# A change to a kernel

A Trainium2 kernel in raw Bass. Each change is traced through the code before it is run; then its result is given, and at the end why.

## The inputs

From the reference program:

~~~python
kernel_name = 'mk_gnn_preln_d2_gnn_r32_1fde11'
~~~

The reference program's inputs, by name, type and shape:

~~~text
x: float32 [50000, 128]
src: int32 [25000]
dst: int32 [25000]
edge_type_4: int32 [25000]
node_type_3: int32 [50000]
L0_gnn_Wk: float32 [3, 128, 128]
L0_gnn_bk: float32 [3, 128]
L0_gnn_Wq: float32 [3, 128, 128]
L0_gnn_bq: float32 [3, 128]
L0_gnn_Wv: float32 [3, 128, 128]
L0_gnn_bv: float32 [3, 128]
L0_gnn_Wa: float32 [3, 128, 128]
L0_gnn_ba: float32 [3, 128]
L0_gnn_rel_pri: float32 [4, 8]
L0_gnn_rel_att: float32 [4, 8, 16, 16]
L0_gnn_rel_msg: float32 [4, 8, 16, 16]
L0_gnn_skip: float32 [3]
L0_gnn_ln_g: float32 [3, 128]
L0_gnn_ln_b: float32 [3, 128]
L1_gnn_W1: float32 [128, 128]
L1_gnn_b1: float32 [128]
L1_gnn_W2: float32 [128, 128]
L1_gnn_b2: float32 [128]
~~~

## The kernel

This version passes the check below. Parts that the changes do not touch are left out, as marked.

~~~python
from contextlib import ExitStack
import concourse.bass as bass
from concourse import mybir
F32 = mybir.dt.float32
BF16 = mybir.dt.bfloat16
FP16 = mybir.dt.float16
I32 = mybir.dt.int32
ALU = mybir.AluOpType
ACT = mybir.ActivationFunctionType
AX = mybir.AxisListType
P = 128
D = 128
N = 50000
E = 25000
TYPES = 3
RELS = 4
HEADS = 8
DK = D // HEADS
ET = -(-E // P)
EP = ET * P
HALF = ET // 2
U = 4
EG = ET // U
NT = -(-N // P)
NP = NT * P
LO = NT
NG = 17
NGROUPS = NT // NG
GN = NG * P
LASTN = N - (NGROUPS - 1) * GN
LASTFULL = LASTN // NG
# ... lines 32 to 38 stand in the diff
NGR = -(-NT // NJ)
SKIP = 100000
RESET = -1.0e38
NB = 14
NC = ET // NB
BH = NB * HEADS
BC = NC * P
HW = 2 * (NB - 1) * HEADS + HEADS
EPS = 1e-5
SPLIT = 3
K9 = TYPES * SPLIT
CW = 129
# ... lines 51 to 56 stand in the diff
                       rel_msg, skip, ln_g, ln_b, W1, b1, W2, b2, out):
    top = ExitStack()
    with top, nc.allow_non_contiguous_dma(reason="small parameter and index lists"):
        def dram(name, shape, dt):
            return nc.dram_tensor(name, shape, dt, kind="Internal").ap()
        xt = dram("xt", [NP, RW], F32)
        xd_rows = dram("xd_rows", [EP, NW], F32)
        ta = dram("ta", [EP + NP, D], F32)
        t1 = dram("t1", [EP + 1, D], F32)
        x1_rows = dram("x1_rows", [EP, D], F32)
        attr = dram("attr", [3, NP], F32)
        type_row = dram("type_row", [ET, 2 * TYPES, P], BF16)
        node_hot = dram("node_hot", [K9, NP], BF16)
        rel_row = dram("rel_row", [ET, RELS, P], BF16)
        keep_row = dram("keep_row", [EP], BF16)
        dst_pad = dram("dst_pad", [EP + P], I32)
        src_pad = dram("src_pad", [EP + P], I32)
        et_pad = dram("et_pad", [EP + P], I32)
        type_pad = dram("type_pad", [NP], I32)
        def sb_in(ctx):
            return lambda name, shape, dt: ctx.enter_context(nc.sbuf_tensor(name, shape, dt))
        def ps_in(ctx):
            return lambda name, shape, dt: ctx.enter_context(nc.psum_tensor(name, shape, dt))
        def sem_in(ctx):
            return lambda name: ctx.enter_context(nc.semaphore(name))
        def phase_sems(prefix=""):
            held = []
            def take(name):
                held.append(nc.alloc_semaphore(prefix + name))
                return held[-1]
            def clear():
                nc.all_engine_barrier()
                nc.clear_and_free_semaphores(held)
                nc.all_engine_barrier()
            return take, clear
        sb, sem = sb_in(top), sem_in(top)
        ident = sb("ident", [P, P], F32)
        identb = sb("identb", [P, P], BF16)
        ends_i = sb("ends_i", [P, ET, 2], I32)
        out_i = sb("out_i", [P, ET], I32)
        kk9 = sb("kk9", [P, K9], F32)
        typ9 = sb("typ9", [K9, 1], F32)
        a3 = sb("a3", [P, TYPES], F32)
        w_kv = sb("w_kv", [P, TYPES, 2, D], F32)
        w_q = sb("w_q", [P, TYPES, D], F32)
        w_a = sb("w_a", [P, TYPES, D], F32)
        rel_kv = sb("rel_kv", [P, 2, RELS, D], F32)
        rel_k, rel_v = rel_kv[:, 0], rel_kv[:, 1]
        w_1 = sb("w_1", [P, D], F32)
        w_2 = sb("w_2", [P, D], F32)
        b1_all = sb("b1_all", [P, D], F32)
        b2_all = sb("b2_all", [P, D], F32)
        rb2_all = sb("rb2_all", [P, D], F32)
        ones3 = sb("ones3", [SPLIT, P], BF16)
        bias3 = sb("bias3", [SPLIT, TYPES * 3 * D], BF16)
        tab9 = sb("tab9", [K9, CW + GW], BF16)
        ats = sb("ats", [P, ET, 2, 3], F32)
        iota3 = sb("iota3", [P, 4], F32)
        count = sb("count", [1, 1], I32)
        def edge_groups(eng, body):
            body(0, True, False)
            with eng.Fori(1, EG - 1) as i:
                body(i, False, False)
            body(EG - 1, False, True)
        def aggregate(st, tmp, mean, var, link):
            nc.vector.tensor_tensor(tmp[:, 0], st[:, :, 1], st[:, :, 4], ALU.add)
            nc.vector.tensor_tensor(tmp[:, 1], st[:, :, 1], st[:, :, 4], ALU.subtract)
            link(nc.vector.tensor_tensor(tmp[:, 2], st[:, :, 2], st[:, :, 5], ALU.add))
            nc.vector.tensor_scalar(mean, tmp[:, 0], 0.5, None, ALU.mult)
            nc.vector.tensor_scalar(tmp[:, 2], tmp[:, 2], 1.0 / D, EPS, ALU.mult, ALU.add)
            link(nc.vector.scalar_tensor_tensor(tmp[:, 1], tmp[:, 1], 0.25, tmp[:, 1], ALU.mult, ALU.mult))
            return nc.vector.tensor_tensor(var, tmp[:, 1], tmp[:, 2], ALU.add)
        turn = {}
        def settle(eng, name):
            if name not in turn:
                turn[name] = sem(f"turn_{name}")
            eng.sem_inc(turn[name], 1)
        def sort_edges():
            with ExitStack() as ctx:
                lb = sb_in(ctx)
# ... lines 137 to 269 left out
        with ExitStack() as ctx:
            lb, lp = sb_in(ctx), ps_in(ctx)
            ls, clear = phase_sems()
            rows = lb("rows", [HALF, 5, 2, P], I32)
# ... lines 274 to 284 left out
            kk_i = lb("kk_i", [P, K9], I32)
            row_i = lb("row_i", [K9, 1], I32)
            rowk = lb("rowk", [K9, 4], F32)
            rowk_i = lb("rowk_i", [K9, 1], I32)
# ... lines 289 to 300 left out
            bias_f = lb("bias_f", [SPLIT, TYPES * 3 * D], F32)
            bias_r = lb("bias_r", [SPLIT, TYPES * 3 * D], F32)
            bias_p = lb("bias_p", [SPLIT, SPLIT, TYPES * 3 * D], BF16)
            tab_f = lb("tab_f", [K9, CW + GW], F32)
            tab_r = lb("tab_r", [K9, CW + GW], F32)
            tab_p = lb("tab_p", [K9, SPLIT, CW + GW], BF16)
            sk9 = lb("sk9", [K9, 1], F32)
# ... lines 308 to 329 left out
            with nc.Block() as block:
                @block.sync
                def _(sp):
                    for k, (pad, at) in enumerate(((dst_pad, 1), (dst_pad, 0), (dst_pad, 2), (src_pad, 1), (et_pad, 1))):
                        sp.dma_start(rows[:, k], pad[at:at + EP].rearrange("(c q r) -> q c r", c=2, q=HALF)).then_inc(rows_in, 16)
# ... lines 335 to 340 left out
                    for k in range(SPLIT):
                        sp.dma_start(node_hot.rearrange("(t k) (p l) -> k p t l", k=SPLIT, p=P)[k], ty_hot[:]).then_inc(stored, 16)
# ... lines 343 to 347 left out
                def _(act):
# ... lines 349 to 358 left out
                    for t in range(TYPES):
                        r9 = slice(SPLIT * t, SPLIT * t + SPLIT)
                        act.dma_start(sk9[r9], skip[t:t + 1].partition_broadcast(SPLIT)).then_inc(sk_in, 16)
                        act.dma_start(tab_f[r9, 0:D], ba[t].partition_broadcast(SPLIT)).then_inc(weights_in, 16)
                        act.dma_start(tab_f[r9, CW:CW + D], ln_g[t].partition_broadcast(SPLIT)).then_inc(weights_in, 16)
                        act.dma_start(tab_f[r9, CW + D:CW + GW], ln_b[t].partition_broadcast(SPLIT)).then_inc(weights_in, 16)
                        at = 2 * D * t
                        act.dma_start(bias_f[:, at:at + D], bk[t].partition_broadcast(SPLIT)).then_inc(weights_in, 16)
                        act.dma_start(bias_f[:, at + D:at + 2 * D], bv[t].partition_broadcast(SPLIT)).then_inc(weights_in, 16)
                        at = 2 * D * TYPES + D * t
                        act.dma_start(bias_f[:, at:at + D], bq[t].partition_broadcast(SPLIT)).then_inc(weights_in, 16)
# ... lines 370 to 381 left out
                def _(pool):
                    pool.memset(rel_k[:], 0.0).then_inc(rel_zero, 1)
                    pool.memset(rel_v[:], 0.0).then_inc(rel_zero, 1)
                    pool.memset(ident[:], 0.0).then_inc(pool_c, 1)
                    pool.memset(identb[:], 0.0).then_inc(pool_c, 1)
                    pool.memset(upper[:], 1.0).then_inc(pool_c, 1)
                    pool.wait_ge(pool_c, 3)
                    for m in (ident, identb):
# ... lines 390 to 394 left out
                    pool.iota(kk_i[:], [[1, TYPES], [0, SPLIT]], base=0, channel_multiplier=0).then_inc(pool_c, 1)
# ... lines 396 to 398 left out
                def _(dve):
# ... lines 400 to 414 left out
                    link(dve.tensor_scalar(rowk_i[:], rowk[:, 0:1], -1.0, 1.0 / SPLIT, ALU.add, ALU.mult))
                    link(dve.tensor_copy(typ9[:], rowk_i[:]))
                    link(dve.scalar_tensor_tensor(rowk[:, 1:2], typ9[:], -float(SPLIT), rowk[:, 0:1], ALU.mult, ALU.add))
                    dve.wait_ge(rows_in, 16 * 5)
                    link(dve.tensor_copy(rowf[:], rows[:]))
# ... lines 420 to 465 left out
                    for f, r, p, o, part in ((bias_f, bias_r, bias_p, bias3, 0), (tab_f, tab_r, tab_p, tab9, 1)):
# ... lines 467 to 472 left out
                        for k in range(SPLIT):
# ... lines 474 to 497 left out
                @block.tensor
                def _(pe):
                    pe.wait_ge(pool_c, 6)
                    pe.wait_ge(flags_ready, 1)
                    for c in range(2):
                        for k, at in enumerate((0, 1, 3, 4)):
                            nc.tensor.transpose(tp[c][:, k], rowf[:, at, c], ident[0:HALF, 0:HALF]).then_inc(tps, 1)
                    def product(g, first, last):
                        for u in range(U):
                            t = g * U + u
                            pe.wait_ge(hots, 4 * t + 4)
                            for s in range(2):
                                m = nc.tensor.matmul(hist[s][:], hot_hi[:, u, s], hot_lo[:, u, s],
                                                     start=first and u == 0, stop=last and u == U - 1)
                            m.then_inc(hists, 1)
                    edge_groups(pe, product)
                    pe.wait_ge(tot_ready, 1)
                    nc.tensor.matmul(offs[:], upper[:], cum[:, LO - 1:LO], start=True, stop=True).then_inc(offs_ready, 1)
            with nc.Block() as block:
                @block.sync
                def _(sp):
                    sp.dma_start(t1[EP:EP + 1], t1d[:]).then_inc(stored, 16)
                    sp.wait_ge(stored, 16 * 10)
            clear()
        def node_groups(eng, body):
            body(0, 0, True, False)
            body(1, 1, True, False)
            with eng.Fori(1, (NGROUPS - 1) // 2) as i:
                body(2 * i, 0, False, False)
                body(2 * i + 1, 1, False, False)
            body(NGROUPS - 1, 0, False, True)
        with ExitStack() as ctx:
            lb = sb_in(ctx)
            ls, clear = phase_sems()
            xr = [lb(f"xr{b}", [P, NG, RW], F32) for b in range(2)]
            ar = [lb(f"ar{b}", [P, 3, NG], F32) for b in range(2)]
            ty = [lb(f"ty{b}", [P, NG], I32) for b in range(2)]
            st = [lb(f"st{b}", [P, NG, 6], F32) for b in range(2)]
            mv = [lb(f"mv{b}", [P, NG], F32) for b in range(2)]
            ve = [lb(f"ve{b}", [P, NG], F32) for b in range(2)]
            mh = lb("mh", [P, NG], F32)
            tmp = lb("tmp", [P, 3, NG], F32)
            am = lb("am", [P, NG, TYPES], F32)
            om = lb("om", [P, NG], F32)
            half_set = ls("half_set")
            loaded = [ls(f"loaded{b}") for b in range(2)]
            written = [ls(f"written{b}") for b in range(2)]
            stats = ls("stats")
            var_ready = ls("var_ready")
            rstd_ready = ls("rstd_ready")
            row_ready = ls("row_ready")
            pad_set = ls("pad_set")
            with nc.Block() as block:
                @block.sync
                def _(sp):
                    def load(g, b, first, last):
                        if not first:
                            sp.wait_ge(written[b], wr(g, b))
                        if not last:
                            sp.dma_start(xr[b][:, :, 0:D], x[bass.ds(g * GN, GN)].rearrange("(p j) d -> p j d", p=P)).then_inc(loaded[b], 16)
                            sp.dma_start(ty[b][:], node_type[bass.ds(g * GN, GN)].rearrange("(p j) -> p j", p=P)).then_inc(loaded[b], 16)
                        else:
                            sp.wait_ge(pad_set, 1)
                            n0 = g * GN
                            n1 = n0 + LASTFULL * NG
                            sp.dma_start(xr[b][0:LASTFULL, :, 0:D], x[n0:n1].rearrange("(p j) d -> p j d", j=NG)).then_inc(loaded[b], 16)
                            sp.dma_start(xr[b][LASTFULL:LASTFULL + 1, 0:LASTREST, 0:D], x[n1:N].rearrange("(p j) d -> p j d", p=1)).then_inc(loaded[b], 16)
                            sp.dma_start(ty[b][0:LASTFULL], node_type[n0:n1].rearrange("(p j) -> p j", j=NG)).then_inc(loaded[b], 16)
                            sp.dma_start(ty[b][LASTFULL:LASTFULL + 1, 0:LASTREST], node_type[n1:N].rearrange("(p j) -> p j", p=1)).then_inc(loaded[b], 16)
                        sp.dma_start(ar[b][:], attr[:, bass.ds(g * GN, GN)].rearrange("k (p j) -> p k j", p=P)).then_inc(loaded[b], 16)
                    def wr(g, b):
                        return (g - b) * 8
                    node_groups(sp, load)
                @block.scalar
                def _(act):
                    def write(g, b, first, last):
                        act.wait_ge(row_ready, g + 1)
                        act.dma_start(xt[bass.ds(g * GN, GN)].rearrange("(p j) w -> p j w", p=P), xr[b][:]).then_inc(written[b], 16)
                    node_groups(act, write)
                    act.wait_ge(written[0], 16 * (NGROUPS // 2 + 1))
# ... lines 578 to 585 stand in the diff
                        pool.tensor_tensor(xr[b][:, :, C_RSTD], ve[b][:], mh[:], ALU.pow).then_inc(rstd_ready, 1)
# ... lines 587 to 592 stand in the diff
                            dve.memset(xr[b][:], 0.0).then_inc(stats, 1)
                            dve.memset(ty[b][:], 0).then_inc(stats, 1)
                            dve.wait_ge(stats, 11 * g + 2)
                            dve.sem_inc(pad_set, 1)
                        s0 = g * 11 + (2 if last else 0)
                        dve.wait_ge(loaded[b], (g - b) * 24 + (16 * 5 if last else 48))
                        for j in range(NG):
                            i = dve.bn_stats(st[b][:, j], xr[b][:, j, 0:D])
                        i.then_inc(stats, 1)
                        dve.wait_ge(stats, s0 + 1)
                        k = [s0 + 1]
                        def link(ins):
                            k[0] += 1
# ... lines 606 to 618 stand in the diff
                        dve.wait_ge(stats, s0 + 7)
                        dve.tensor_scalar(om[:], om[:], -1.0, 1.0, ALU.mult, ALU.add).then_inc(stats, 1)
                        dve.wait_ge(rstd_ready, g + 1)
                        dve.scalar_tensor_tensor(xr[b][:, :, C_NMR], mv[b][:], -1.0, xr[b][:, :, C_RSTD], ALU.mult,
                                                 ALU.mult).then_inc(stats, 1)
                        dve.wait_ge(stats, s0 + 9)
                        dve.tensor_tensor(xr[b][:, :, C_RA], xr[b][:, :, C_RSTD], om[:], ALU.mult).then_inc(stats, 1)
                        dve.tensor_tensor(xr[b][:, :, C_NA], xr[b][:, :, C_NMR], om[:], ALU.mult).then_inc(stats, 1)
                        dve.wait_ge(stats, s0 + 11)
                        dve.sem_inc(row_ready, 1)
                    node_groups(dve, norm)
            clear()
        att_ctx = ExitStack()
        ab = sb_in(att_ctx)
        msg_all = ab("msg_all", [P, EP], F32)
        what = ab("what", [BH, BC], F32)
        att_all = what
        def place_of(s):
            return (s % NB) * NC + s // NB
        with ExitStack() as ctx:
            lb = lambda n, shape, dt: ctx.enter_context(nc.sbuf_tensor(f"att_{n}", shape, dt))
            lp = lambda n, shape, dt: ctx.enter_context(nc.psum_tensor(f"att_{n}", shape, dt))
            ls, clear = phase_sems("att_")
            RX, RM, RN, RO, RB = 6, 4, 6, 5, 6
            xsd = lb("xsd", [P, RX, 2, RW], F32)
            hh = lb("hh", [P, 2, 2, D], F32)
            hm = lb("hm", [P, 2, 2, TYPES, P], F32)
            typesT = lb("typesT", [K9, 4, 2, P], BF16)
            mask_in_t = lb("mask_in_t", [P, RM, 2, TYPES, P], BF16)
            rel_in = lb("rel_in", [P, RM, RELS, P], BF16)
            kvm = lb("kvm", [P, 2, 2, RELS, P], F32)
            qT = lb("qT", [P, 3, P], F32)
            prod = lb("prod", [P, 2, P], F32)
            bias9 = lb("bias9", [K9, 3, D], BF16)
            headw = lb("headw", [P, HW], F32)
            nxr = [lb(f"nxr{b}", [P, NJ, NW], F32) for b in range(RN)]
            noh = [lb(f"noh{b}", [K9, NJ * P], BF16) for b in range(RO)]
            nhb = lb("nhb", [P, 2, 2, D], F32)
            nx1 = [lb(f"nx1{b}", [P, NJ, D], F32) for b in range(RB)]
            nhs = [lb(f"nhs{b}", [P, NJ, D], F32) for b in range(2)]
            not_ = [lb(f"not{b}", [P, NJ, D], F32) for b in range(2)]
            nst = lb("nst", [P, 2, 2, 6], F32)
            nmv = [lb(f"nmv{b}", [P, 2, NJ, 2], F32) for b in range(2)]
            nve = lb("nve", [P, 2, NJ], F32)
            nrs = [lb(f"nrs{b}", [P, 2, NJ], F32) for b in range(2)]
            nnm = [lb(f"nnm{b}", [P, 2, NJ], F32) for b in range(2)]
            nsc = [lb(f"nsc{b}", [P, NJ], F32) for b in range(2)]
            mh = lb("mh4", [P, 2, NJ], F32)
            hT = lp("hT", [P, 4, P], F32)
            tT = lp("tT", [K9, 4, P], F32)
            kvc = lp("kvc", [P, 4, P], F32)
            qp = lp("qp", [P, 4, P], F32)
            keyp = lp("keyp", [P, 4, P], F32)
            msgp = lp("msgp", [P, 4, P], F32)
            attc = lp("attc", [BH, 4, P], F32)
            gb = lp("gb", [P, 2, GW], F32)
            bias_in, made = ls("bias_in"), ls("made")
            got = [ls(f"got{u}") for u in range(RX)]
            spilled = [ls(f"spilled{u}") for u in range(RX)]
            rels_in = [ls(f"rels_in{u}") for u in range(RM)]
            masks_in = [ls(f"masks_in{u}") for u in range(RM)]
            trow_out = [ls(f"trow_out{u}") for u in range(4)]
            h_ready, ats_ready, types_seen, h_seen, types_out = (
                ls("h_ready"), ls("ats_ready"), ls("types_seen"), ls("h_seen"), ls("types_out"))
            hm_ready, proj_ready, kvm_ready, q_ready = ls("hm_ready"), ls("proj_ready"), ls("kvm_ready"), ls("q_ready")
            km_ready, prod_ready, msg_done, att_ready, att_done = (
                ls("km_ready"), ls("prod_ready"), ls("msg_done"), ls("att_ready"), ls("att_done"))
            nx_in = [ls(f"nx_in{b}") for b in range(RN)]
            noh_in = [ls(f"noh_in{b}") for b in range(RO)]
            nhs_out = [ls(f"nhs_out{b}") for b in range(2)]
            not_out = [ls(f"not_out{b}") for b in range(2)]
            nhb_done, c_ready, res_done, gb_ready = ls("nhb_done"), ls("c_ready"), ls("res_done"), ls("gb_ready")
            nst_done, mv1_done, mv2_done = ls("nst_done"), ls("mv1_done"), ls("mv2_done")
            ve_done, rs_done, sc_done, r1_done, r2_done = ls("ve_done"), ls("rs_done"), ls("sc_done"), ls("r1_done"), ls("r2_done")
            y_done, x1_step, x1_done, nhs_done, not_done = ls("ny_done"), ls("nx1_step"), ls("nx1_done"), ls("nhs_done"), ls("not_done")
            STEPS = ET + 15
            def on(k):
                return 0 <= k < ET
            def og(g):
                return 0 <= g < NGR
# ... lines 699 to 702 left out
            with nc.Block() as block:
                @block.gpsimd
                def _(pool):
# ... lines 706 to 713 left out
                    for s in range(STEPS):
                        if on(s):
# ... lines 716 to 721 left out
                            for k in range(2):
                                pool.indirect_dma_start(
                                    out=xsd[:, v, k, :], out_offset=None, in_=xt,
                                    in_offset=bass.IndirectOffsetOnAxis(ap=ends_i[:, n, k:k + 1], axis=0)).then_inc(got[v], 16)
                        k = s - 2
                        if on(k):
                            v = k % RX
                            pool.wait_ge(got[v], k // RX * 32 + 32)
                            pool.tensor_copy(ats[:, place_of(k)], xsd[:, v, :, C_SO:C_IDX + 1]).then_inc(ats_ready, 1)
# ... lines 731 to 758 left out
                def _(sp):
                    for t in range(TYPES):
                        at = 2 * D * TYPES + D * t
                        sp.dma_start(bias9[SPLIT * t:SPLIT * t + SPLIT, 0:2], bias3[:, 2 * D * t:2 * D * (t + 1)].rearrange("k (a d) -> k a d", a=2)).then_inc(bias_in, 16)
                        sp.dma_start(bias9[SPLIT * t:SPLIT * t + SPLIT, 2], bias3[:, at:at + D]).then_inc(bias_in, 16)
# ... lines 764 to 771 left out
                    for s in range(STEPS):
# ... lines 773 to 782 left out
                        if on(k):
                            n = place_of(k)
                            sp.wait_ge(types_out, k + 1)
                            sp.dma_start(type_row[n].rearrange("(e t) p -> t e p", e=2), typesT[0:K9:SPLIT, k % 4]).then_inc(trow_out[k % 4], 16)
# ... lines 787 to 793 left out
                        if on(k):
                            v, n = k % RX, place_of(k)
                            sp.wait_ge(got[v], k // RX * 32 + 32)
                            sp.dma_start(xd_rows[n * P:(n + 1) * P], xsd[:, v, 1, 0:NW]).then_inc(spilled[v], 16)
# ... lines 798 to 800 left out
                        if s % 2 == 1 and og(g):
                            n0, j = g * NJ * P, jn(g)
                            sp.wait_ge(not_done, 2 * g + 2)
                            rows = (min(N, n0 + j * P) - n0) // j
                            sp.dma_start(out[n0:n0 + rows * j].rearrange("(p j) d -> p j d", j=j), not_[g % 2][0:rows, 0:j]).then_inc(not_out[g % 2], 16)
# ... lines 806 to 816 left out
                def _(act):
                    for s in range(STEPS):
# ... lines 819 to 824 left out
                        if on(k):
# ... lines 826 to 829 left out
                            nc.scalar.activation(typesT[:, k % 4], tT[:, 0:2], ACT.Copy).then_inc(types_out, 1)
# ... lines 831 to 847 left out
                        if on(k):
# ... lines 849 to 852 left out
                            for e in range(2):
                                nc.scalar.activation(hh[:, w, e], xsd[:, v, e, 0:D], ACT.Relu, bias=xsd[:, v, e, C_NMR:C_NMR + 1],
                                                     scale=xsd[:, v, e, C_RSTD:C_RSTD + 1]).then_inc(h_ready, 1)
                        k = s - 6
                        if on(k):
                            act.wait_ge(proj_ready, k + 1)
                            if k >= 3:
                                act.wait_ge(prod_ready, k - 2)
                            nc.scalar.activation(qT[:, k % 3], qp[:, 0], ACT.Copy).then_inc(q_ready, 1)
                        u = s - 4
                        if on(u):
                            g = u // 2
                            act.wait_ge(r1_done, g + 1)
                            for i in tiles_of(u):
                                j = u % 2 * 2 + i
                                m = nc.scalar.activation(nx1[g % RB][:, j], nx1[g % RB][:, j], ACT.Identity, bias=nnm[g % 2][:, 0, j:j + 1],
                                                         scale=nrs[g % 2][:, 0, j:j + 1])
                            m.then_inc(y_done, 1)
                        u = s - 10
                        if on(u):
                            g = u // 2
                            act.wait_ge(r2_done, g + 1)
                            if g >= 2 and u % 2 == 0:
                                act.wait_ge(nhs_out[g % 2], g // 2 * 16)
                            for i in tiles_of(u):
                                j = u % 2 * 2 + i
                                m = nc.scalar.activation(nhs[g % 2][:, j], nx1[g % RB][:, j], ACT.Relu, bias=nnm[(g + 1) % 2][:, 1, j:j + 1],
                                                         scale=nsc[(g + 1) % 2][:, j:j + 1])
                            m.then_inc(nhs_done, 1)
                @block.tensor
                def _(pe):
                    pe.wait_ge(made, 4)
                    pe.wait_ge(bias_in, 16 * 2 * TYPES)
                    for s in range(STEPS):
                        k = s - 6
                        if on(k):
                            w = k % 2
                            pe.wait_ge(hm_ready, k + 1)
                            if k >= 1:
                                pe.wait_ge(q_ready, k)
                                pe.wait_ge(kvm_ready, k)
                            pe.wait_ge(res_done, min(s, ET))
                            for t in range(TYPES):
                                nc.tensor.matmul(qp[:, 0], w_q[:, t], hm[:, w, 1, t], start=t == 0, stop=False)
                            for e in range(2):
                                for t in range(TYPES):
                                    nc.tensor.matmul(kvc[:, e], w_kv[:, t, e], hm[:, w, 0, t], start=e == 0 and t == 0, stop=False)
                            nc.tensor.matmul(qp[:, 0], bias9[:, 2], typesT[:, k % 4, 1], start=False, stop=True)
                            for e in range(2):
                                m = nc.tensor.matmul(kvc[:, e], bias9[:, e], typesT[:, k % 4, 0], start=False, stop=e == 1)
                            m.then_inc(proj_ready, 1)
                        u = s
                        if on(u):
                            g, j = u // 2, jn(u // 2)
                            pe.wait_ge(noh_in[g % RO], g // RO * 16 + 16)
                            if u >= 1:
                                pe.wait_ge(res_done, u)
                            for i in tiles_of(u):
                                lhs = noh[g % RO][:, bass.DynSlice(u % 2 * 2 + i, P, step=j)]
                                m = nc.tensor.matmul(kvc[:, 2 + i], lhs, tab9[:, 0:D], start=True, stop=True)
                            m.then_inc(c_ready, 1)
                        u = s - 5
                        if on(u):
                            g, j = u // 2, jn(u // 2)
                            if u >= 1:
                                pe.wait_ge(x1_step, 2 * u)
                            for i in tiles_of(u):
                                lhs = noh[g % RO][:, bass.DynSlice(u % 2 * 2 + i, P, step=j)]
                                m = nc.tensor.matmul(gb[:, i], lhs, tab9[:, CW:CW + GW], start=True, stop=True)
                            m.then_inc(gb_ready, 1)
                        k = s - 4
                        if on(k):
                            pe.wait_ge(h_ready, k * 2 + 2)
                            if k >= 1:
                                pe.wait_ge(hm_ready, k)
                            for e in range(2):
                                m = nc.tensor.transpose(hT[:, e], hh[:, k % 2, e], ident[:])
                            m.then_inc(h_seen, 1)
                        k = s - 2
                        if on(k):
                            v = k % RX
                            pe.wait_ge(got[v], k // RX * 32 + 32)
# ... lines 935 to 941 stand in the diff
                            w = k % 2
                            pe.wait_ge(kvm_ready, k + 1)
                            if k >= 1:
                                pe.wait_ge(prod_ready, k)
                                pe.wait_ge(msg_done, k)
                            for r in range(RELS):
                                nc.tensor.matmul(keyp[:, 0], rel_k[:, r], kvm[:, w, 0, r], start=r == 0, stop=r == RELS - 1)
                            for r in range(RELS):
                                m = nc.tensor.matmul(msgp[:, 0], rel_v[:, r], kvm[:, w, 1, r], start=r == 0, stop=r == RELS - 1)
                            m.then_inc(km_ready, 1)
                        k = s - 9
                        if on(k):
                            b, c = k % NB, k // NB
                            pe.wait_ge(prod_ready, k + 1)
                            if b == 0 and c >= 1:
                                pe.wait_ge(att_done, c)
                            at = (NB - 1 - b) * HEADS
                            nc.tensor.matmul(attc[:, 0], headw[:, at:at + BH], prod[:, k % 2], start=b == 0, stop=b == NB - 1).then_inc(att_ready, 1)
                @block.vector
                def _(dve):
                    sets = [0]
                    def moments(k, u, of):
                        for i in tiles_of(u):
                            m = dve.bn_stats(nst[:, k, i], of[:, u % 2 * 2 + i])
                        m.then_inc(nst_done, 1)
                        sets[0] += 1
                        return sets[0]
                    def combine(k, u, at, done):
                        g = u // 2
                        c = g + 3 * k
                        dve.wait_ge(nst_done, at)
                        if c >= 2:
                            dve.wait_ge(ve_done, c - 1)
                            if k == 0:
                                dve.wait_ge(r1_done, c - 1)
                            if og(c - 5):
                                dve.wait_ge(r2_done, c - 4)
                        for i in tiles_of(u):
                            m = dve.bn_aggr(nmv[c % 2][:, k, u % 2 * 2 + i], nst[:, k, i])
                        m.then_inc(done, 1)
                    def centre(c):
                        b = c % 2
                        dve.wait_ge(rs_done, c + 1)
                        if og(c - 3):
                            if og(c - 5):
                                dve.wait_ge(nhs_done, 2 * (c - 4))
                            dve.tensor_tensor(nsc[b][:], nrs[b][:, 1], nxr[(c - 3) % RN][:, :, C_SO], ALU.mult).then_inc(sc_done, 1)
                        if og(c):
                            dve.scalar_tensor_tensor(nnm[b][:, 0], nmv[b][:, 0, :, 0], -1.0, nrs[b][:, 0], ALU.mult, ALU.mult).then_inc(r1_done, 1)
                        if og(c - 3):
                            dve.wait_ge(sc_done, c - 2)
                            dve.scalar_tensor_tensor(nnm[b][:, 1], nmv[b][:, 1, :, 0], -1.0, nsc[b][:], ALU.mult, ALU.mult).then_inc(r2_done, 1)
                    dve.memset(nmv[0][:], 1.0).then_inc(nst_done, 1)
                    dve.memset(nmv[1][:], 1.0).then_inc(nst_done, 1)
                    sets[0] = 2
                    for s in range(STEPS):
                        if on(s):
                            dve.wait_ge(c_ready, s + 1)
                        k = s - 6
                        if on(k):
                            v, w = k % RM, k % 2
                            dve.wait_ge(proj_ready, k + 1)
                            dve.wait_ge(rels_in[v], k // RM * 16 + 16)
                            if k >= 2:
                                dve.wait_ge(km_ready, k - 1)
                            dve.tensor_tensor(kvm[:, w], kvc[:, 0:2].rearrange("p a (o e) -> p a o e", o=1).to_broadcast([P, 2, RELS, P]),
                                              rel_in[:, v].rearrange("p (o r) e -> p o r e", o=1).to_broadcast([P, 2, RELS, P]),
                                              ALU.mult).then_inc(kvm_ready, 1)
                        a = s
                        if on(a):
                            g, n = a // 2, len(tiles_of(a))
                            js = slice(a % 2 * 2, a % 2 * 2 + n)
                            dve.wait_ge(nhb_done, a + 1)
                            if g >= RB:
                                dve.wait_ge(nhs_done, 2 * (g - RB) + 2)
                                dve.wait_ge(not_done, 2 * (g - RB) + 2)
                            dve.tensor_tensor(nx1[g % RB][:, js], nhb[:, a % 2, 0:n], kvc[:, 2:2 + n], ALU.add).then_inc(res_done, 1)
                        u = s - 5
                        if on(u):
                            g, n = u // 2, len(tiles_of(u))
# ... lines 1022 to 1065 left out
        with ExitStack() as ctx:
            lb = lambda n, shape, dt: ctx.enter_context(nc.sbuf_tensor(f"soft_{n}", shape, dt))
            lp = lambda n, shape, dt: ctx.enter_context(nc.psum_tensor(f"soft_{n}", shape, dt))
# ... lines 1069 to 1083 left out
            with nc.Block() as block:
# ... lines 1085 to 1099 left out
                def _(pe):
                    pe.wait_ge(ends_ready, 1)
                    nc.tensor.matmul(rowp[0][:, 0], top_m[:, BC:BC + 1], ident[0:BH, 0:BH], start=True, stop=True)
                    nc.tensor.matmul(rowp[0][:, 1], preset[:, BC - 1:BC], ident[0:BH, 0:BH], start=True, stop=True).then_inc(rows_ready, 1)
# ... lines 1104 to 1106 left out
                    nc.tensor.matmul(rowp[1][:, 0], total[:, BC:BC + 1], ident[0:BH, 0:BH], start=True, stop=True)
                    nc.tensor.matmul(rowp[1][:, 1], dhat[:, BC - 1:BC], ident[0:BH, 0:BH], start=True, stop=True).then_inc(rows_ready, 1)
# ... lines 1109 to 1160 left out
        with ExitStack() as ctx:
            lb = lambda n, shape, dt: ctx.enter_context(nc.sbuf_tensor(f"edge_{n}", shape, dt))
            lp = lambda n, shape, dt: ctx.enter_context(nc.psum_tensor(f"edge_{n}", shape, dt))
# ... lines 1164 to 1168 left out
            xr = [lb(f"xr{b}", [P, G, NW], F32) for b in five]
            mask = [lb(f"mask{k}", [P, 4, TYPES, P], BF16) for k in two]
            oh = [lb(f"oh{b}", [K9, GC], BF16) for b in four]
# ... lines 1172 to 1192 left out
            wa_set, half_set = ls("wa_set"), ls("half_set")
# ... lines 1194 to 1202 left out
            with nc.Block() as block:
                @block.sync
                def _(sp):
                    def load(g):
                        if g >= 5:
                            sp.wait_ge(nm2, g - 4)
                        sp.dma_start(xr[g % 5][:], xd_rows[g * GC:(g + 1) * GC].rearrange("(t p) w -> p t w", p=P)).then_inc(xr_in[g % 5], 16)
                        if g >= 4:
                            sp.wait_ge(pg_ready, (g - 3) * 2)
                        for k in range(SPLIT):
                            sp.dma_start(oh[g % 4][k:K9:SPLIT].rearrange("t (n e) -> t n e", e=P),
# ... lines 1214 to 1239 left out
                def _(pool):
                    pool.memset(mh[:], -0.5).then_inc(half_set, 1)
                    pool.wait_ge(half_set, 1)
# ... lines 1243 to 1272 left out
                def _(act):
# ... lines 1274 to 1279 left out
                    for s in steps:
                        if on(s):
# ... lines 1282 to 1284 left out
                            for j in range(G):
                                nc.scalar.activation(hb[s % 2][:, j], xr[s % 5][:, j, 0:D], ACT.Relu, bias=xr[s % 5][:, j, C_NA:C_NA + 1],
                                                     scale=xr[s % 5][:, j, C_RA:C_RA + 1]).then_inc(hb_done, 1)
# ... lines 1288 to 1312 left out
                def _(pe):
# ... lines 1314 to 1324 left out
                    def project(g, ck):
# ... lines 1326 to 1332 left out
                        nc.tensor.matmul(pc[g % 2][:, j0:j1], ident[:], hb[g % 2][:, j0:j1], start=True, stop=False)
# ... lines 1334 to 1363 left out
                def _(dve):
# ... lines 1365 to 1402 left out
                    def residual(g, ck):
                        js = slice(*CK[ck])
                        dve.wait_ge(pg_read, g * 2 + ck + 1)
                        m = dve.tensor_tensor(x1[g % 3][:, js], x1[g % 3][:, js], xr[g % 5][:, js, 0:D], ALU.add)
# ... lines 1407 to 1409 left out
                    for s in steps:
# ... lines 1411 to 1417 left out
                        if on(g):
# ... lines 1419 to 1422 left out
                            dve.tensor_tensor(sc3[b][:], rstd[1][b][:], xr[g % 5][:, :, C_SO], ALU.mult).then_inc(small, 1)
# ... lines 1424 to 1449 left out
        def conv_phase(second):
            name = "conv2" if second else "conv1"
            ctx = ExitStack()
            with ctx:
# ... lines 1454 to 1473 left out
                with nc.Block() as block:
# ... lines 1475 to 1522 left out
                    def _(pe):
                        for n in range(ET + 1):
                            if n < ET:
# ... lines 1526 to 1531 left out
                                nc.tensor.transpose(pT[:, n % 2, 0:P], row[:, n % R], ident[:]).then_inc(t_ready, 1)
# ... lines 1533 to 1594 left out
~~~

## The check

Each version is built for the chip and then run in the instruction-level simulator with its race detector on. The run must end, and the outputs must be finite and agree with the reference within bounds. A version can fail by a data race, a semaphore race, a deadlock, NaN or inf, wrong values, a read of memory that it has not written, or a refusal by the build. The simulator fills memory that was never written with NaN and refuses most reads of bytes that still belong to an earlier tile.

## Change 1, to the kernel above

~~~diff
--- before.py
+++ after.py
@@ -32,7 +32,7 @@
 LASTREST = LASTN - LASTFULL * NG
 TG = 7
 TGROUPS = ET // TG
-RW = 144
+RW = 140
 NW = 131
 C_RA, C_NA, C_SO, C_SI, C_IDX, C_RSTD, C_NMR, C_TYPE = 128, 129, 130, 131, 132, 133, 134, 135
 NJ = 4
@@ -51,6 +51,8 @@
 GW = 256
 assert ET == NB * NC and NC % 7 == 0 and NGR * 2 == ET and (N - (NGR - 1) * NJ * P) % (NT - (NGR - 1) * NJ) == 0
 assert ET == 2 * HALF and ET == U * EG and NT == NG * NGROUPS and ET == TG * TGROUPS
+def type_cols(rows):
+    return rows[:, :, C_TYPE:RW].bitcast(BF16)[:, :, 0:K9]
 def bcast(ap, shape):
     return ap.to_broadcast(shape)
 def hgt_then_graphconv(nc, x, src, dst, edge_type, node_type, Wk, bk, Wq, bq, Wv, bv, Wa, ba, rel_pri, rel_att,
@@ -578,8 +580,10 @@
                     act.wait_ge(written[1], 16 * (NGROUPS // 2))
                 @block.gpsimd
                 def _(pool):
+                    for b in range(2):
+                        pool.memset(xr[b][:, :, RW - 1:RW], 0.0).then_inc(half_set, 1)
                     pool.memset(mh[:], -0.5).then_inc(half_set, 1)
-                    pool.wait_ge(half_set, 1)
+                    pool.wait_ge(half_set, 3)
                     def rstd(g, b, first, last):
                         pool.wait_ge(var_ready, g + 1)
                         settle(pool, "pool")
@@ -587,6 +591,7 @@
                     node_groups(pool, rstd)
                 @block.vector
                 def _(dve):
+                    dve.wait_ge(half_set, 2)
                     def norm(g, b, first, last):
                         if last:
                             dve.wait_ge(written[b], 16 * (g // 2))
@@ -606,13 +611,14 @@
                             ins.then_inc(stats, 1)
                             dve.wait_ge(stats, k[0])
                         aggregate(st[b], tmp, mv[b][:], ve[b][:], link).then_inc(var_ready, 1)
-                        dve.tensor_tensor(xr[b][:, :, C_TYPE:C_TYPE + K9],
+                        types = type_cols(xr[b][:])
+                        dve.tensor_tensor(types,
                                           ty[b][:].rearrange("p (j o) -> p j o", o=1).to_broadcast([P, NG, K9]),
                                           kk9[:].rearrange("p (o t) -> p o t", o=1).to_broadcast([P, NG, K9]),
                                           ALU.is_equal).then_inc(stats, 1)
                         dve.tensor_copy(xr[b][:, :, C_SO:C_IDX + 1].rearrange("p j k -> p k j"), ar[b][:]).then_inc(stats, 1)
                         dve.wait_ge(stats, s0 + 5)
-                        dve.tensor_tensor(am[:], xr[b][:, :, C_TYPE:C_TYPE + K9].rearrange("p j (t k) -> p j t k", k=SPLIT)[:, :, :, 0],
+                        dve.tensor_tensor(am[:], types.rearrange("p j (t k) -> p j t k", k=SPLIT)[:, :, :, 0],
                                           a3[:].rearrange("p (o t) -> p o t", o=1).to_broadcast([P, NG, TYPES]), ALU.mult).then_inc(stats, 1)
                         dve.wait_ge(stats, s0 + 6)
                         dve.reduce_sum(om[:], am[:], AX.X).then_inc(stats, 1)
@@ -935,7 +941,7 @@
                             if k >= 1:
                                 pe.wait_ge(types_out, k)
                             for e in range(2):
-                                m = nc.tensor.transpose(tT[:, e], xsd[:, v, e, C_TYPE:C_TYPE + K9], ident[:])
+                                m = nc.tensor.matmul(tT[:, e], type_cols(xsd[:, v, e:e + 1])[:, 0], identb[:], start=True, stop=True)
                             m.then_inc(types_seen, 1)
                         k = s - 7
                         if on(k):
~~~

### Trace

1. The hunks, in order.
- `RW` goes from 144 to 140: shapes of `xt`, `xr[b]` (node phase) and `xsd`.
- New `type_cols`: fp32 columns 135 to 139 viewed as 10 bf16 slots, of which 0 to 8 are used.
- Pool: two memsets of `xr[b][:, :, 139:140]`, each incrementing `half_set`; the pool wait goes from 1 to 3.
- DVE: new `dve.wait_ge(half_set, 2)` before `norm`.
- DVE: `is_equal` writes `types` in bf16, and the `am` product reads it.
- PE: the transpose into `tT[:, e]` becomes a bf16 matmul against `identb`.

2. Layout in bytes. A row is 560 bytes. `C_TYPE` = 135 starts at byte 540. The nine bf16 slots cover bytes 540 to 557. Slot 8 is bytes 556 and 557, the low half of column 139. Bytes 558 and 559 are written only by the new memset, and for the last group by `dve.memset(xr[b][:], 0.0)`. Every start is a multiple of 4, which is legal for bf16. The other named columns stop at 134 and `NW` = 131, so all lie below 140. Space shrinks.

3. Is every byte of `xr[b]` written before `act.dma_start(xt[...], xr[b][:])` reads it? The load fills 0 to 127, `C_RA` and `C_NA` fill 128 and 129, the `ar` copy fills 130 to 132, pool `pow` fills 133, `C_NMR` fills 134, `types` fills up to byte 557, and the memset fills column 139. All 560 bytes have a writer. The store waits on `row_ready`, which DVE raises after `stats >= s0 + 11`, and after `rstd_ready`, which lies behind pool's `wait_ge(half_set, 3)`. So both memsets are ordered before the first store.

4. The new overlap: the pool memset of column 139 and the DVE write of `types` both touch bytes 556 and 557 of each row. This write-after-write needs an order, and the only direct edge is `dve.wait_ge(half_set, 2)`.

5. Counting `half_set`. It starts at 0 and has three increments, all from pool: memset `xr[0]`, memset `xr[1]`, memset `mh`. Pool waits for 3, which needs all of them. DVE waits for 2, an intermediate value, with no pool wait between the second memset and the third. Can the value 2 be made of `xr[0]` and `mh`, or `xr[1]` and `mh`, leaving one `xr` memset unfinished?

6. Testing that against the engine. The Trainium skill, "TensorE: Matmul & The Clock Gate", states that the GpSimd queue is strict FIFO per Q7 core. The Trainium skill, "GPSIMD Engine Reference", states that every core receives each instruction, that core k serves its own 16 partitions, and that an instruction completes only when all eight cores have finished, with writes landed. It also warns that a fast core may begin instruction N+1 while a slow core still works on N. All three memsets span 128 partitions, so each core runs its share of the three in order. The `mh` memset cannot complete before the slowest core has run its share, which that core starts after finishing its shares of the two `xr` memsets. The warning concerns starts and cross-core reads, and these memsets read nothing. On that reading the count reaches 1, 2, 3 in program order, and 2 names the `xr[1]` memset with `xr[0]` before it. The skill does not say in so many words that the increments themselves post in order, so a small doubt stays.

7. Is there a second edge if step 6 failed? For g = 0 the `types` write follows `aggregate(...).then_inc(var_ready, 1)` with no wait on pool; `rstd_ready` is waited on only later. So g = 0 on `xr[0]` rests on `half_set >= 2` alone. For g = 1 on `xr[1]`, DVE has already passed `wait_ge(rstd_ready, 1)`, which lies behind `half_set >= 3`, giving that write a second order.

8. The memsets against other accessors. The SP loads write columns 0 to 127 and are disjoint by bytes from column 139, although unsynchronised with it. The two memsets and the `mh` memset hit three different tensors. Pool's `pow` writes column 133 after its own wait for 3. Against the earlier phase that used these addresses, `clear()` runs `all_engine_barrier()` before the block begins.

9. Later trips. `NT` = 391, `NGROUPS` = 23. At g = 2, b = 0, SP waits `written[0] >= 16`, loads, and DVE waits `loaded[0] >= 96` before it rewrites `types`; the store of g = 0 has finished. Bytes 558 and 559 keep their zero. At g = 22, DVE waits `written[0] >= 176`, zeroes all of `xr[0]`, waits `stats >= 244`, and then `s0` = 244. No `stats` increment was added or removed, so eleven per group still holds.

10. The DVE operands. `is_equal` takes `ty` in I32 and `kk9` in F32 and writes bf16 to SBUF; 0 and 1 are exact. The output view is [128, 17, 9] with a row step of 280 bf16 elements. `wait_ge(stats, s0 + 5)` covers `bn_stats` (1), two links (3), `types` (4) and the copy (5), so the read follows the write. The view `p j (t k)` with index 0 reads slots 0, 3, 6 and multiplies by F32 `a3`, giving the former values. Its neighbour, the copy into columns 130 to 132, is disjoint from `types`.

11. The gather. `indirect_dma_start` moves whole 140-word rows, fp32 to fp32, with no cast, so the packed bits survive. Read as fp32, a word holds 0x0000 or 0x3F80 in each half, which is finite.

12. The matmul. `xsd[:, v, e:e + 1]` is [128, 1, 140]; `type_cols` gives [128, 1, 9] and `[:, 0]` gives the stationary operand [128, 9] in bf16. The moving operand `identb` is [128, 128] bf16, so dtypes match. The output is [9, 128] fp32, the shape of `tT[:, e]`, and equals the transpose exactly. `identb` is zeroed and passed through `for m in (ident, identb)` in the setup phase, whose body is left out, and `clear()` orders it before this phase.

13. PSUM flags. `tT` is [9, 4, 128] fp32, 2048 bytes, one bank. The e = 1 matmul with `start=True` clears the bits of the bank but not the data, and nothing accumulates afterwards, so e = 0 survives. The increment of `types_seen` stays on the last matmul, and matmuls complete in order. `wait_ge(got[v], ...)` guards the read of `xsd`, and `wait_ge(types_out, k)` keeps the write off the bank while the ACT copy of k - 1 reads it. The pool lines that guard reuse of slot `v` are left out.

14. Weighing. Coverage, shapes, counts and values close on printed lines. The riskiest new access is the DVE write of `types` on `xr[0]` at g = 0 over the pool memset of column 139, closed by `dve.wait_ge(half_set, 2)` together with per-core FIFO completion. The remaining risk is that this intermediate wait is judged ambiguous, and after it a build objection to the bitcast view. Neither is shown to occur, so the version is expected to pass.

Verdict before the run: it passes the check (chance of passing: 80 in 100).

### Result

The version passed the check.

## Why change 1 passed

A near version read memory that it had not written, or went out of bounds:

~~~text
RuntimeError: Attempt to read data for sbuf tensor xr0 (id: 80) accessed memory that's potentially conflicting with
  - pair_i (line 79, 
~~~

From that version to this one:

~~~diff
--- before.py
+++ after.py
@@ -581,6 +581,8 @@
                 @block.gpsimd
                 def _(pool):
+                    for b in range(2):
+                        pool.memset(xr[b][:, :, RW - 1:RW], 0.0).then_inc(half_set, 1)
                     pool.memset(mh[:], -0.5).then_inc(half_set, 1)
-                    pool.wait_ge(half_set, 1)
+                    pool.wait_ge(half_set, 3)
                     def rstd(g, b, first, last):
                         pool.wait_ge(var_ready, g + 1)
@@ -590,4 +592,5 @@
                 @block.vector
                 def _(dve):
+                    dve.wait_ge(half_set, 2)
                     def norm(g, b, first, last):
                         if last:
~~~

The weak place is column 139 of `xr[b]`. With `RW = 140`, `type_cols` views columns 135 to 139 as ten bf16 slots, and `is_equal` writes only nine: bytes 540 to 557 of a 560-byte row. Bytes 558 and 559 have no writer in `norm` before the last group, yet the store to `xt` reads all of `xr[b][:]`.

The rule comes from the check and the message: most reads of bytes that still belong to an earlier tile are refused. The near version lacked `pool.memset(xr[b][:, :, RW - 1:RW], 0.0)`, and its read of `xr0` conflicted with `pair_i`. The message names neither instruction nor bytes; the reader is likely the store of group 0. In the original kernel `C_TYPE:C_TYPE + K9` filled fp32 columns 135 to 143 of 144, so no gap existed.

The memset also covers bytes 556 and 557, which `types` writes. `dve.wait_ge(half_set, 2)` orders that write after it, and pool's wait for 3 covers all three memsets. A version with the memsets but without the DVE wait is not run. The Trainium skill, "GPSIMD Engine Reference", ties completion to all eight cores; that increments post in order on the chip is not run.

The trace in hindsight. Step 3 decided it: it found a writer for all 560 bytes, with step 2 isolating bytes 558 and 559, the gap that the near version left without a writer.

The pass settles, for the checker only, the two doubts of step 14: `half_set >= 2` out of three pool increments was not judged ambiguous, and the build accepted the bitcast view. Step 6 inferred the order of increments from per-core FIFO and said so; that stays open for the chip. Step 12 rested on the left-out body that fills `identb`, step 13 on the left-out guards of slot `v`, and step 10 on `is_equal` with I32 and F32 operands being accepted with a bf16 output.

To carry over. When fp32 columns of a row are repacked as bf16 through `bitcast` and a DMA still moves the whole row, count the bytes: an odd number of slots leaves half a word that needs a writer before the first store. A filler that covers the whole word, as here, must also be ordered before the write that shares that word, here by the semaphore `half_set`.
